# A change to a kernel

A Trainium2 kernel in Tile for eight cores. Each change is traced through the code before it is run; then its result is given, and at the end why.

## The inputs

From the reference program:

~~~python
kernel_name = 'mk_macaron_d1_jaxref_r8_7b21a2'
_drawn_inputs = setup_float32
def setup_float32(seed: int=0):
    np.random.seed(seed)
    _w = jnp.asarray
    def _L0_attn_setup():
        import jax, jax.numpy as jnp
        import numpy as np
        HIDDEN = 256
        N_HEADS = 16
        N_KV_HEADS = 4
        HEAD_DIM = 128
        THETA = 10000.0
        MASK_NEG = -2.3819763e+38
        def apply_rotary_emb(x, theta=THETA):
            B, S, H, D = x.shape
            half = D // 2
            freqs = 1.0 / theta ** (jnp.arange(0, D, 2, dtype=jnp.float32) / D)
            ang = jnp.arange(S, dtype=jnp.float32)[:, None] * freqs[None, :]
            cos = jnp.cos(ang)[None, :, None, :]
            sin = jnp.sin(ang)[None, :, None, :]
            xf = x.astype(jnp.float32)
            x1, x2 = (xf[..., :half], xf[..., half:])
            real = x1 * cos - x2 * sin
            imag = x1 * sin + x2 * cos
            return jnp.concatenate([real, imag], axis=-1).astype(x.dtype)
        key = jax.random.key(0)
        k1, k2, k3 = jax.random.split(key, 3)
        B, S = (2, 256)
        lim_qkv = 1.0 / np.sqrt(HIDDEN)
        lim_o = 1.0 / np.sqrt(N_HEADS * HEAD_DIM)
        x = jax.random.normal(k1, (B, S, HIDDEN), dtype=jnp.float32)
        Wqkv = jax.random.uniform(k2, (HIDDEN, (N_HEADS + 2 * N_KV_HEADS) * HEAD_DIM), minval=-lim_qkv, maxval=lim_qkv, dtype=jnp.float32)
        Wo = jax.random.uniform(k3, (N_HEADS * HEAD_DIM, HIDDEN), minval=-lim_o, maxval=lim_o, dtype=jnp.float32)
        return {'x': x, 'Wqkv': Wqkv, 'Wo': Wo}
    _L0_attn_in = _L0_attn_setup()
    def _L0_ffn_setup():
        import jax, jax.numpy as jnp
        import numpy as np
        B, T, D, F, E, K = (2, 128, 256, 96, 16, 2)
        key = jax.random.key(0)
        k0, k1, k2, k3, k4 = jax.random.split(key, 5)
        scale = 0.02
        return {'x': jax.random.normal(k0, (B, T, D), dtype=jnp.float32), 'router_w': jax.random.normal(k1, (D, E), dtype=jnp.float32) * scale, 'gate_w': jax.random.normal(k2, (E, D, F), dtype=jnp.float32) * scale, 'up_w': jax.random.normal(k3, (E, D, F), dtype=jnp.float32) * scale, 'down_w': jax.random.normal(k4, (E, F, D), dtype=jnp.float32) * scale}
    _L0_ffn_in = _L0_ffn_setup()
    _d = {'L0_attn_x': _L0_attn_in['x'], 'L0_attn_Wqkv': _L0_attn_in['Wqkv'], 'L0_attn_Wo': _L0_attn_in['Wo'], 'L0_ffn_router_w': _L0_ffn_in['router_w'], 'L0_ffn_gate_w': _L0_ffn_in['gate_w'], 'L0_ffn_up_w': _L0_ffn_in['up_w'], 'L0_ffn_down_w': _L0_ffn_in['down_w']}
    _x0 = _d['L0_attn_x']
    _d['L0_attn_x'] = jax.random.normal(jax.random.fold_in(jax.random.key(0), 1), (4, 512, 256), dtype=_x0.dtype)
    del _x0
    return _d
def setup_float32(seed=0):
    import zlib
    import numpy as np
    out = dict(_drawn_inputs(seed))
    spreads = {}
    factors = {'L0_ffn_router_w': 8.0,
     'L0_ffn_gate_w': 7.789,
     'L0_ffn_up_w': 7.719,
     'L0_ffn_down_w': 7.69}
    for name, (base, spread) in spreads.items():
        noise = np.random.default_rng([zlib.crc32(name.encode()), seed]).standard_normal(out[name].shape)
        drawn = base * np.exp(spread * noise) if base else spread * noise
        out[name] = jnp.asarray(drawn.astype(out[name].dtype))
    for name, factor in factors.items():
        out[name] = (out[name] * factor).astype(out[name].dtype)
    return out
def setup_inputs():
    return {k: jnp.asarray(v).astype(jnp.bfloat16) for k, v in setup_float32(0).items()}
~~~

## The kernel

This version passes the check below.

~~~python
import numpy as np
import ml_dtypes
from concourse import mybir, bass
from concourse.libnrt import PhysicalAddress
import concourse.replica_groups as rg
dt = mybir.dt
A = mybir.ActivationFunctionType
OP = mybir.AluOpType
F32, F16, BF = dt.float32, dt.float16, dt.bfloat16
PSUM = bass.MemoryType.PSUM
ENG = mybir.EngineType
def input_shard_spec():
    return {"L0_attn_x": (("core_a", "core_b"), None, None)}
def _tables():
    half = 64
    fr = 1.0 / 10000.0 ** (np.arange(0, 128, 2, dtype=np.float64) / 128)
    cs = np.zeros((2, 128, 2, 256), np.float32)
    bias = np.zeros((2, 128, 2), np.float32)
    for h in range(2):
        pos = np.concatenate([h * 128 + np.arange(128), (3 - h) * 128 + np.arange(128)])
        ang = (pos[None, :].astype(np.float32) * fr[:, None].astype(np.float32)).astype(np.float64)
        c, s = np.cos(ang), np.sin(ang)
        cs[h, :half, 0] = c
        cs[h, half:, 0] = c
        cs[h, :half, 1] = -s
        cs[h, half:, 1] = s
        bias[h, :, 0] = 0.0 if h == 1 else -1e30
        bias[h, :, 1] = 0.0 if h == 0 else -1e30
    msk = np.zeros((2, 128, 2, 4, 128), np.float32)
    for h in range(2):
        blk = (h, 3 - h, 1 - h, 2 + h)
        for t in range(2):
            qp = blk[t] * 128 + np.arange(128)
            for i in range(4):
                kp = blk[i] * 128 + np.arange(128)
                msk[h, :, t, i] = np.where(kp[None, :] <= qp[:, None], 0.0, -1e30)
    sel = np.zeros((16, 4, 128), np.float32)
    for j in range(4):
        for p in range(128):
            e = 4 * j + p // 32
            sel[e, j, p] = 0.25
    perm = np.zeros((128, 128), np.float32)
    for d in range(128):
        perm[(d + 64) % 128, d] = 1.0
    return (cs.astype(ml_dtypes.bfloat16), bias, sel.astype(np.float16), np.eye(128, dtype=np.float16),
            perm.astype(ml_dtypes.bfloat16), msk.reshape(2, 128, 2, 512).astype(ml_dtypes.bfloat16))
def kernel(tc, ins, outs):
    nc = tc.nc
    x = ins["L0_attn_x"]
    wqkv_d, wo_d = ins["L0_attn_Wqkv"], ins["L0_attn_Wo"]
    rw_d, gw_d, uw_d, dw_d = (ins["L0_ffn_" + n] for n in ("router_w", "gate_w", "up_w", "down_w"))
    out = outs[0]
    cs_n, bias_n, sel_n, id_n, perm_n, msk_n = _tables()
    cs_d = nc.inline_tensor(cs_n, name="rope_cs")
    bias_d = nc.inline_tensor(bias_n, name="part_bias")
    sel_d = nc.inline_tensor(sel_n, name="sel_tab")
    perm_d = nc.inline_tensor(perm_n, name="perm_tab")
    msk_d = nc.inline_tensor(msk_n, name="mask_tab")
    id_d = nc.inline_tensor(id_n, name="ident_tab")
    from contextlib import ExitStack
    with ExitStack() as es:
        cst = es.enter_context(tc.tile_pool(name="cst", bufs=1))
        sm = es.enter_context(tc.tile_pool(name="sm", bufs=4))
        wk = es.enter_context(tc.tile_pool(name="wk", bufs=3))
        ps = es.enter_context(tc.tile_pool(name="ps", bufs=3, space=PSUM))
        gw = cst.tile([128, 2, 1536], BF, name="gw")
        uw = cst.tile([128, 2, 1536], BF, name="uw")
        def load_gu(eng, w, wd, j, k):
            eng.dma_start(out=w[:, k, j * 384:(j + 1) * 384].rearrange("d (e f) -> d e f", e=4),
                          in_=wd[4 * j:4 * j + 4, k * 128:(k + 1) * 128, :].rearrange("e d f -> d e f"))
        wz = cst.tile([128, 512], BF, name="wz")
        nc.vector.memset(wz[:], 0.0)
        hv = nc.vector.partition_id() % 2
        gat = [cst.tile([128, 8, 256], BF, name="gat%d" % t) for t in range(2)]
        xb4 = cst.tile([128, 4, 256], BF, name="xb4")
        xsrc = x[0].rearrange("(a p) d -> p a d", p=128)
        nc.sync.dma_start(out=xb4[:, 0:2], in_=xsrc[:, 0:2])
        nc.scalar.dma_start(out=xb4[:, 2:4], in_=xsrc[:, 2:4])
        ident = cst.tile([128, 128], F16, name="ident")
        nc.scalar.dma_start(out=ident[:], in_=id_d[:])
        load_gu(nc.sync, gw, gw_d, 0, 0)
        load_gu(nc.scalar, gw, gw_d, 0, 1)
        load_gu(nc.sync, uw, uw_d, 0, 0)
        load_gu(nc.sync, uw, uw_d, 0, 1)
        rw = cst.tile([128, 2, 16], BF, name="rw")
        nc.sync.dma_start(out=rw[:], in_=rw_d.rearrange("(k p) e -> p k e", p=128))
        for j in range(1, 4):
            for (w, wd) in ((gw, gw_d), (uw, uw_d)):
                for k in range(2):
                    load_gu(nc.sync, w, wd, j, k)
            if j == 1:
                sel = cst.tile([16, 4, 128], F16, name="sel")
                nc.sync.dma_start(out=sel[:], in_=sel_d[:])
        pid = nc.sync.partition_id()
        hh = pid % 2
        dw = cst.tile([128, 12, 256], BF, name="dw")
        for j in range(4):
            nc.sync.dma_start(out=dw[:, 3 * j:3 * j + 3],
                              in_=dw_d.rearrange("e f d -> (e f) d").rearrange("(j p c) d -> p j c d", j=4, c=3)[:, j])
        wqkv = cst.tile([128, 2, 3072], BF, name="wqkv")
        wsrc = wqkv_d.rearrange("(k p) f -> p k f", p=128)
        nc.sync.dma_start(out=wqkv[:, :, 2048:3072], in_=wsrc[:, :, 2048:3072])
        nc.sync.dma_start(out=wqkv[:, :, 0:1024], in_=wsrc[:, :, 0:1024])
        perm = cst.tile([128, 128], BF, name="perm")
        nc.sync.dma_start(out=perm[:], in_=perm_d[:])
        cs = cst.tile([128, 2, 256], BF, name="cs")
        nc.sync.dma_start(out=cs[:], in_=cs_d[bass.ds(hh, 1)].rearrange("o p a t -> (o p) a t"))
        pb = cst.tile([128, 2], F32, name="pb")
        nc.sync.dma_start(out=pb[:], in_=bias_d[bass.ds(hh, 1)].rearrange("o p a -> (o p) a"))
        nc.sync.dma_start(out=wqkv[:, :, 1024:2048], in_=wsrc[:, :, 1024:2048])
        wo = cst.tile([128, 16, 256], BF, name="wo")
        msk = cst.tile([128, 2, 512], BF, name="msk")
        def load_wo(a, b):
            nc.sync.dma_start(out=wo[:, a:b], in_=wo_d.rearrange("(h p) d -> p h d", p=128)[:, a:b])
        load_wo(0, 6)
        ones = cst.tile([128, 128], BF, name="ones")
        nhalf = cst.tile([128, 1], F32, name="nhalf")
        nc.gpsimd.memset(nhalf[:], -0.5)
        dmy = cst.tile([128, 1], F32, name="dmy")
        nc.scalar.activation(dmy[:], nhalf[:, 0:1], A.Silu)
        kv = [cst.tile([128, 1028], BF, name="kv%d" % t) for t in range(2)]
        kvp = [cst.tile([128, 1028], BF, name="kvp%d" % t) for t in range(2)]
        kT, vA, kTp, vAp = ([q[t][:, a:b].rearrange("p (g d) -> p g d", g=4) for t in range(2)]
                            for (q, a, b) in ((kv, 0, 512), (kv, 512, 1028), (kvp, 0, 512), (kvp, 512, 1028)))
        for t in range(2):
            nc.gpsimd.memset(vA[t][:, :, 128:129], 1.0)
        nc.gpsimd.memset(ones[:], 1.0)
        def pa(shape=(128, 512), d=F32, name="pa"):
            return ps.tile(list(shape), d, name=name, tag="pa")
        def pv(shape=(128, 512), d=F32, name="pv"):
            return ps.tile(list(shape), d, name=name, tag="pv")
        vcopy, acopy = nc.vector.tensor_copy, nc.scalar.copy
        def tsl(t):
            return slice(t * 128, (t + 1) * 128)
        xs = [xb4[:, bass.ds(hv, 1)].rearrange("p o d -> p (o d)"),
              xb4[:, bass.ds(3 - hv, 1)].rearrange("p o d -> p (o d)")]
        class Ln:
            def __init__(self, xin, add=None):
                self.x, self.add = xin, add
                self.t = {}
            def tile(self, pool, shape, d, name):
                if name not in self.t:
                    self.t[name] = pool.tile(shape, d, name=name)
                return self.t[name]
            def s0(self):
                nc.vector.tensor_tensor(self.x, self.add[0], self.add[1], op=OP.add)
            def s1(self):
                self.st = self.tile(sm, [128, 6], F32, "st")
                nc.vector.bn_stats(self.st[:], self.x)
            def s2(self):
                self.mv = self.tile(sm, [128, 2], F32, "mv")
                nc.vector.bn_aggr(self.mv[:], self.st[:])
            def s3(self):
                ve = self.tile(sm, [128, 1], F32, "ve")
                nc.vector.tensor_scalar(ve[:], self.mv[:, 1:2], 1e-5, None, OP.add)
                self.rs = self.tile(sm, [128, 1], F32, "rs")
                nc.gpsimd.tensor_tensor(self.rs[:], ve[:], nhalf[:], op=OP.pow)
            def s4(self):
                self.xm = self.tile(wk, [128, 256], F32, "xm")
                nc.vector.tensor_scalar(self.xm[:], self.x, self.mv[:, 0:1], None, OP.subtract)
            def a(self):
                if self.add:
                    self.s0()
                self.s1(); self.s2(); self.s3(); self.s4()
                return self
            def ab(self):
                if self.add:
                    self.s0()
                self.s1(); self.s2(); self.s3()
                return self
            def bb(self):
                self.hi = self.tile(wk, [128, 256], F16, "hi")
                nc.vector.tensor_scalar(self.hi[:], self.x, self.mv[:, 0:1], self.rs[:], OP.subtract, OP.mult)
                return self
            def b(self):
                self.hi = self.tile(wk, [128, 256], F16, "hi")
                nc.vector.tensor_scalar(self.hi[:], self.xm[:], self.rs[:], None, OP.mult)
                return self
            def c(self):
                self.lo = self.tile(wk, [128, 256], F16, "lo")
                nc.vector.scalar_tensor_tensor(self.lo[:], self.xm[:], self.rs[:], self.hi[:], OP.mult, OP.subtract)
                return self
        def tpose(src, xT, t, cp):
            tp = (pv if cp is vcopy else pa)(shape=(128, 2, 128), d=F16, name="tp")
            for k in range(2):
                nc.tensor.transpose(tp[:, k], src[:, k * 128:(k + 1) * 128], ident[:])
            cp(xT[:, :, tsl(t)], tp[:])
        class Moe:
            def __init__(self, nm):
                self.xT = cst.tile([128, 2, 256], F16, name="xT" + nm)
                self.lT = cst.tile([128, 2, 256], F16, name="lT" + nm)
                self.cT = cst.tile([16, 256], F16, name="cT" + nm)
                self.cb = [cst.tile([128, 4, 128], F16, name="cb%d%s" % (t, nm)) for t in range(2)]
                self.hs = {(t, j): cst.tile([128, 3, 128], F16, name="h%d%d%s" % (t, j, nm))
                           for t in range(2) for j in range(4)}
                self.ln, self.gu, self.su, self.ch = {}, {}, {}, {}
            def t_hi(self, t):
                tpose(self.ln[t].hi, self.xT, t, vcopy)
            def t_lo(self, t, cp):
                tpose(self.ln[t].lo, self.lT, t, cp)
            def router(self, tl, mid=None):
                n = len(tl)
                lg = pv(shape=(128, n, 16), name="lg")
                for q, t in enumerate(tl):
                    i = 0
                    for src in (self.xT, self.lT):
                        for k in range(2):
                            nc.tensor.matmul(lg[:, q], src[:, k, tsl(t)], rw[:, k], start=i == 0, stop=i == 3)
                            i += 1
                m8 = sm.tile([128, n, 8], F32, name="m8_%d" % n)
                for q in range(n):
                    nc.vector.max(m8[:, q], lg[:, q])
                ss = sm.tile([128, n, 1], F32, name="ss%d" % n)
                nc.vector.tensor_tensor(ss[:], m8[:, :, 0:1], m8[:, :, 1:2], op=OP.add)
                if mid:
                    mid()
                z = sm.tile([128, n, 16], F32, name="z%d" % n)
                nc.vector.scalar_tensor_tensor(z[:], lg[:], 2.0, ss[:].broadcast_to([128, n, 16]), OP.mult, OP.subtract)
                th = sm.tile([128, n, 16], F32, name="th%d" % n)
                nc.scalar.activation(th[:], z[:], A.Tanh, scale=0.5)
                mk = sm.tile([128, n, 16], F32, name="mk%d" % n)
                nc.vector.tensor_tensor(mk[:], lg[:], m8[:, :, 1:2].broadcast_to([128, n, 16]), op=OP.is_ge)
                ch = sm.tile([128, n, 16], F16, name="ch%d" % n)
                nc.vector.scalar_tensor_tensor(ch[:], th[:], 1.0, mk[:], OP.add, OP.mult)
                for q, t in enumerate(tl):
                    self.ch[t] = ch[:, q]
            def ctr(self, tl):
                n = len(tl)
                ct = pv(shape=(16, n, 128), d=F16, name="ct")
                for q, t in enumerate(tl):
                    nc.tensor.transpose(ct[:, q], self.ch[t], ident[:])
                nc.vector.tensor_copy(self.cT[:, tl[0] * 128:(tl[-1] + 1) * 128], ct[:].rearrange("p t q -> p (t q)"))
            def cbm(self, t, cp):
                c = (pv if cp is vcopy else pa)(shape=(128, 4, 128), name="cp")
                for j in range(4):
                    nc.tensor.matmul(c[:, j], sel[:, j], self.cT[:, tsl(t)], start=True, stop=True)
                cp(self.cb[t][:], c[:])
            def gum(self, t, j, mid=None):
                if (t, j) not in self.gu:
                    self.gu[t, j] = (pa(shape=(128, 3, 128), name="gp"), pv(shape=(128, 3, 128), name="up"))
                gp, up = self.gu[t, j]
                for (acc, w) in ((gp, gw), (up, uw)):
                    for c in range(3):
                        for k in range(2):
                            nc.tensor.matmul(acc[:, c], w[:, k, j * 384 + c:j * 384 + c + 382:3],
                                             self.xT[:, k, tsl(t)], start=k == 0, stop=k == 1)
                    if acc is gp and mid:
                        mid()
            def act(self, t, j):
                gp, up = self.gu[t, j]
                s = wk.tile([128, 3, 128], F32, name="s")
                nc.scalar.activation(s[:], gp[:], A.Silu)
                su = wk.tile([128, 3, 128], F16, name="su", bufs=8)
                nc.vector.tensor_tensor(su[:], s[:], up[:], op=OP.mult)
                self.su[t, j] = su
            def last(self, t, j):
                for c in range(3):
                    gp, up = pa(shape=(128, 128), name="gp1"), pv(shape=(128, 128), name="up1")
                    s = wk.tile([128, 128], F32, name="s1")
                    su = wk.tile([128, 128], F16, name="su1")
                    for (acc, w) in ((gp, gw), (up, uw)):
                        for k in range(2):
                            nc.tensor.matmul(acc[:], w[:, k, j * 384 + c:j * 384 + c + 382:3],
                                             self.xT[:, k, tsl(t)], start=k == 0, stop=k == 1)
                    nc.scalar.activation(s[:], gp[:], A.Silu)
                    nc.vector.tensor_tensor(su[:], s[:], up[:], op=OP.mult)
                    nc.vector.tensor_tensor(self.hs[t, j][:, c], su[:], self.cb[t][:, j], op=OP.mult)
            def hm(self, t, j, eng=None):
                (eng or nc.vector).tensor_tensor(self.hs[t, j][:], self.su[t, j][:],
                                                 self.cb[t][:, j:j + 1].broadcast_to([128, 3, 128]), op=OP.mult)
            def down(self, t, y, js):
                for j in js:
                    for c in range(3):
                        nc.tensor.matmul(y[:], self.hs[t, j][:, c], dw[:, 3 * j + c],
                                         start=(j == 0 and c == 0), stop=(j == 3 and c == 2))
        def ytile(t):
            return ps.tile([128, 256], F32, name="y%d" % t, tag="py", bufs=2)
        es.enter_context(tc.manual_schedule(engines={ENG.PE, ENG.DVE, ENG.Activation, ENG.Pool, ENG.SP}))
        x1 = cst.tile([128, 2, 256], F32, name="x1")
        aT = cst.tile([128, 2, 256], F16, name="aT")
        m = Moe("a")
        wps = ps.tile([128, 512], F32, name="warm", tag="py", bufs=2)
        def warm(*ns):
            for n in ns:
                nc.tensor.matmul(wps[:, 0:n], wz[:, 0:128], wz[:, 0:n], start=True, stop=True)
        warm(*(48,) * 88)
        l0, l1 = m.ln[0], m.ln[1] = Ln(xs[0]), Ln(xs[1])
        l0.a(); l1.s1(); l0.b(); l1.s2(); l1.s3(); l1.s4()
        m.t_hi(0)
        warm(512, 512)
        l1.b()
        m.gum(0, 0, lambda: m.t_hi(1))
        l0.c()
        m.act(0, 0)
        l1.c()
        m.gum(1, 0); m.act(1, 0)
        m.gum(0, 1, lambda: [m.t_lo(t, acopy) for t in range(2)])
        m.router([0, 1], lambda: m.act(0, 1))
        m.gum(1, 1); m.act(1, 1)
        m.gum(0, 2)
        m.ctr([0, 1])
        m.act(0, 2)
        m.gum(1, 2, lambda: (m.cbm(0, acopy), m.cbm(1, acopy)))
        m.hm(0, 0); m.hm(0, 1)
        m.hm(1, 0, nc.gpsimd); m.hm(1, 1, nc.gpsimd)
        m.hm(0, 2)
        m.act(1, 2)
        m.hm(1, 2, nc.gpsimd)
        m.gum(0, 3)
        m.act(0, 3)
        m.hm(0, 3)
        y = ytile(0)
        m.down(0, y, range(4))
        la = [Ln(x1[:, 0], (y[:], xs[0])), None]
        m.gum(1, 3)
        la[0].ab()
        m.act(1, 3)
        m.hm(1, 3)
        la[0].bb()
        nc.scalar.activation(dmy[:], m.su[1, 3][:, 0, 0:1], A.Exp, scale=0.0)
        y = ytile(1)
        m.down(1, y, range(4))
        tpose(la[0].hi, aT, 0, vcopy)
        la[1] = Ln(x1[:, 1], (y[:], xs[1]))
        groups = [list(range(8))]
        def target(base, r):
            return PhysicalAddress.from_phys(rg.logical_to_physical_core_id(base + r))
        kraw = cst.tile([128, 4, 256], BF, name="kraw")
        raw = [cst.tile([128, 16, 128], BF, name="raw%d" % t) for t in range(2)]
        rot = [cst.tile([128, 16, 128], BF, name="rot%d" % t) for t in range(2)]
        qT = [cst.tile([128, 16, 128], BF, name="qT%d" % t) for t in range(2)]
        qc = {}
        def Kp(t):
            kp = pa(shape=(128, 4, 128), name="kp")
            for g in range(4):
                for k in range(2):
                    c0 = 2048 + g * 128
                    nc.tensor.matmul(kp[:, g], wqkv[:, k, c0:c0 + 128], aT[:, k, tsl(t)], start=k == 0, stop=k == 1)
            nc.scalar.copy(kraw[:, :, tsl(t)], kp[:])
        def Vp(t):
            vp = pa(shape=(128, 4, 128), name="vp")
            for k in range(2):
                nc.tensor.matmul(vp[:], aT[:, k, tsl(t)], wqkv[:, k, 2560:3072], start=k == 0, stop=k == 1)
            nc.scalar.copy(vA[t][:, :, 0:128], vp[:])
        rps = {}
        def Kr(t):
            rps[t] = pv(shape=(128, 4, 128), name="rp")
            nc.tensor.matmul(rps[t][:], perm[:], kraw[:, :, tsl(t)], start=True, stop=True)
        kc = {}
        def Kc(t):
            kc[t] = wk.tile([128, 4, 128], BF, name="kc")
            nc.vector.tensor_tensor(kc[t][:], kraw[:, :, tsl(t)], cs[:, 0:1, tsl(t)].broadcast_to([128, 4, 128]), op=OP.mult)
        def Ks(t):
            ks = wk.tile([128, 4, 128], BF, name="ks")
            nc.vector.tensor_tensor(ks[:], rps[t][:], cs[:, 1:2, tsl(t)].broadcast_to([128, 4, 128]), op=OP.mult)
            nc.vector.tensor_tensor(kT[t], kc[t][:], ks[:], op=OP.add)
        def Qp(t, g):
            qp = pa(shape=(128, 4, 128), name="qp")
            for a in range(4):
                for k in range(2):
                    c0 = g * 512 + a * 128
                    nc.tensor.matmul(qp[:, a], wqkv[:, k, c0:c0 + 128], aT[:, k, tsl(t)], start=k == 0, stop=k == 1)
            nc.scalar.copy(raw[t][:, 4 * g:4 * g + 4], qp[:])
            if g % 2 == 1:
                hs = slice(8 * (g // 2), 8 * (g // 2) + 8)
                nc.sync.dma_start(out=rot[t][0:64, hs], in_=raw[t][64:128, hs])
                nc.sync.dma_start(out=rot[t][64:128, hs], in_=raw[t][0:64, hs])
        def Qc(t, f, eng=None):
            hs = slice(8 * f, 8 * f + 8)
            qc[t, f] = wk.tile([128, 8, 128], BF, name="qc", bufs=4)
            (eng or nc.vector).tensor_tensor(qc[t, f][:], raw[t][:, hs], cs[:, 0:1, tsl(t)].broadcast_to([128, 8, 128]), op=OP.mult)
        qs = {}
        def Qs(t, f):
            hs = slice(8 * f, 8 * f + 8)
            qs[t, f] = wk.tile([128, 8, 128], BF, name="qs")
            nc.vector.tensor_tensor(qs[t, f][:], rot[t][:, hs], cs[:, 1:2, tsl(t)].broadcast_to([128, 8, 128]), op=OP.mult)
        def Qa(t, f):
            hs = slice(8 * f, 8 * f + 8)
            nc.vector.tensor_tensor(qT[t][:, hs], qc[t, f][:], qs[t, f][:], op=OP.add)
        def Qf(t, f):
            Qs(t, f)
            Qa(t, f)
        atT = [cst.tile([128, 16, 128], BF, name="atT%d" % t) for t in range(2)]
        SC = 128.0 ** -0.5
        with tc.collective(replica_groups=groups, shared_outs=[kvp[0][:], kvp[1][:], gat[0][:], gat[1][:]], sems=6) as cc:
            def send(t):
                for arm in tc.SwitchCoreId([ENG.Pool], n=128):
                    me = arm.logical % 8
                    d = target(arm.logical - me, me ^ 1)
                    cc.remote_dma(out_ap=kvp[t][:], in_ap=kv[t][:], pid=d.pnc, routing_id=d.rid,
                                  dma_engine_mask=rg.get_dma_mask_from_physical(arm.pa.phys, d.phys),
                                  remote_sem=cc.sems[3 * t])
            Qp(0, 0); Qp(0, 1)
            la[1].ab().bb()
            Qc(0, 0, nc.gpsimd)
            Kp(0); Vp(0)
            Kc(0)
            Qp(0, 2)
            tpose(la[1].hi, aT, 1, vcopy)
            Kr(0)
            Ks(0)
            send(0)
            Qp(0, 3)
            load_wo(6, 12)
            Qs(0, 0)
            Qc(0, 1, nc.gpsimd)
            Kp(1); Vp(1)
            Kc(1)
            Qa(0, 0)
            Qp(1, 0)
            Kr(1)
            Ks(1)
            Qp(1, 1)
            send(1)
            Qp(1, 2)
            Qf(0, 1)
            Qp(1, 3)
            Qc(1, 0)
            load_wo(12, 16)
            nc.sync.dma_start(out=msk[:], in_=msk_d[bass.ds(hh, 1)].rearrange("o p t k -> (o p) t k"))
            for t in range(2):
                cc.wait_inc(cc.sems[3 * t], 16, acquire=[kvp[t][:]])
            BL = [(kT, vA, 0, 0, True, None), (kT, vA, 0, 1, False, None), (kT, vA, 1, 1, True, None),
                  (kTp, vAp, 0, 0, False, 0), (kTp, vAp, 0, 1, False, None), (kTp, vAp, 1, 1, False, 1)]
            x2 = cst.tile([128, 2, 256], F32, name="x2")
            m = Moe("b")
            pts, ans = {}, {}
            rall = [cst.tile([128, 16, 1], F32, name="rall%d" % t) for t in range(2)]
            LO, HI = 1e-25, 1e25
            bads = {}
            def flag(t):
                a = sm.tile([128, 16], F32, name="fa")
                r = rall[t][:].rearrange("p h o -> p (h o)")
                nc.vector.tensor_scalar(a[:], r, LO, None, OP.is_ge)
                ok = sm.tile([128, 16], BF, name="fok")
                nc.vector.scalar_tensor_tensor(ok[:], r, HI, a[:], OP.is_le, OP.mult)
                bads[t] = ok
            def flag2():
                fp = pv(shape=(1, 16), name="fp")
                for t in range(2):
                    nc.tensor.matmul(fp[:], ones[:, 0:1], bads[t][:], start=t == 0, stop=t == 1)
                tot = sm.tile([1, 1], F32, name="ftot")
                nc.vector.tensor_reduce(tot[:], fp[:], axis=mybir.AxisListType.X, op=OP.add)
                bad = sm.tile([1, 1], dt.int32, name="fbad")
                nc.vector.tensor_scalar(bad[:], tot[:], 4095.5, None, OP.is_lt)
                return bad
            def safe(t):
                if True:
                    k4 = wk.tile([128, 4, 4, 128], BF, name="k4", bufs=1)
                    for i, src in enumerate((kT[0], kT[1], kTp[0], kTp[1])):
                        nc.vector.tensor_copy(k4[:, :, i], src)
                    mx = sm.tile([128, 16], F32, name="mx")
                    for h in range(16):
                        sp = pa(name="sq")
                        nc.tensor.matmul(sp[:], qT[t][:, h], k4[:, h // 4].rearrange("p b k -> p (b k)"),
                                         start=True, stop=True)
                        sq = wk.tile([128, 512], F32, name="sqm", bufs=2)
                        nc.vector.tensor_tensor(sq[:], sp[:], msk[:, t], op=OP.add)
                        nc.vector.tensor_reduce(mx[:, h:h + 1], sq[:], axis=mybir.AxisListType.X, op=OP.max)
                    mb = sm.tile([128, 16], BF, name="mb")
                    nc.vector.tensor_copy(mb[:], mx[:])
                    mt = pv(shape=(16, 128), name="mt")
                    nc.tensor.matmul(mt[:], mb[:], ident[:], start=True, stop=True)
                    md = wk.tile([16, 16, 128], BF, name="md", bufs=1)
                    nc.vector.tensor_tensor(md[:], mt[:].rearrange("p (o q) -> p o q", o=1).broadcast_to([16, 16, 128]),
                                            ident[0:16, 0:16].rearrange("p (h o) -> p h o", o=1).broadcast_to([16, 16, 128]),
                                            op=OP.mult)
                    ns = [n for n in range(6) if BL[n][3] == t]
                    for g in range(4):
                        mp = pv(shape=(128, 4, 128), name="mp")
                        nc.tensor.matmul(mp[:], ones[0:16, :], md[:, 4 * g:4 * g + 4], start=True, stop=True)
                        ms = wk.tile([128, 4, 128], F32, name="ms", bufs=1)
                        nc.vector.tensor_copy(ms[:], mp[:])
                        o4 = pv(name="o4")
                        for i, n in enumerate(ns):
                            S(g, n, ms)
                            pt = pts[g, n][:].rearrange("p h q -> p (h q)")
                            nc.tensor.matmul(o4[:], BL[n][1][BL[n][2]][:, g, 0:128], pt,
                                             start=i == 0, stop=i == len(ns) - 1)
                        for n in ns[1:]:
                            nc.vector.tensor_tensor(pts[g, ns[0]][:], pts[g, ns[0]][:], pts[g, n][:], op=OP.add)
                        l4 = pv(name="l4")
                        nc.tensor.matmul(l4[:], ones[:], pts[g, ns[0]][:].rearrange("p h q -> p (h q)"),
                                         start=True, stop=True)
                        ri = wk.tile([128, 512], F32, name="ri", bufs=1)
                        nc.vector.reciprocal(ri[:], l4[:])
                        nc.vector.tensor_tensor(atT[t][:, 4 * g:4 * g + 4].rearrange("p h q -> p (h q)"), o4[:], ri[:],
                                                op=OP.mult)
                    ys = yo[t] if t == 1 else ytile(t)
                    for h in range(16):
                        nc.tensor.matmul(ys[:], atT[t][:, h], wo[:, h], start=h == 0, stop=h == 15)
                    if t == 0:
                        nc.vector.tensor_tensor(x2[:, t], ys[:], x1[:, t], op=OP.add)
            def S(g, n, md=None):
                kk, vv, bi, t, diag, bcol = BL[n]
                sp = pa(shape=(128, 4, 128), name="sp")
                nc.tensor.matmul(sp[:], kk[bi][:, g], qT[t][:, 4 * g:4 * g + 4], start=True, stop=True)
                if md is not None:
                    sd = wk.tile([128, 4, 128], F32, name="sqm", bufs=2)
                    nc.vector.tensor_tensor(sd[:], sp[:], md[:], op=OP.subtract)
                    sp = sd
                pt = wk.tile([128, 4, 128], BF, name="pt", bufs=16)
                if bcol is None:
                    nc.scalar.activation(pt[:], sp[:], A.Exp, scale=SC)
                else:
                    nc.scalar.activation(pt[:], sp[:], A.Exp, scale=SC, bias=pb[:, bcol:bcol + 1])
                if diag:
                    nc.gpsimd.affine_select(out=pt[:], in_=pt[:], pattern=[[0, 4], [1, 128]],
                                            compare_op=OP.is_ge, fill=0.0, base=0, channel_multiplier=-1)
                pts[g, n] = pt
            ops = {}
            def AVm(g, t, jp, tag="pv"):
                if jp == 0:
                    ans[g, t] = wk.tile([128, 4, 128], F16, name="an", bufs=5)
                ns = [n for n in range(6) if BL[n][3] == t]
                op = ops[g, t, jp] = ps.tile([128, 2, 129], F32, name="op", tag=tag, bufs=2 if tag == "py" else 3)
                for j in range(2):
                    for i, n in enumerate(ns):
                        nc.tensor.matmul(op[:, j], pts[g, n][:, 2 * jp + j], BL[n][1][BL[n][2]][:, g],
                                         start=i == 0, stop=i == len(ns) - 1)
            def rl(g, t, jp):
                return rall[t][:, 4 * g + 2 * jp:4 * g + 2 * jp + 2]
            def AVr(g, t, jp):
                nc.vector.reciprocal(rl(g, t, jp), ops[g, t, jp][:, :, 128:129])
            def AVn(g, t, jp, act=False):
                op, an = ops[g, t, jp], ans[g, t]
                if act:
                    for j in range(2):
                        nc.scalar.activation(an[:, 2 * jp + j], op[:, j, 0:128], A.Copy, scale=rl(g, t, jp)[:, j])
                else:
                    nc.vector.tensor_tensor(an[:, 2 * jp:2 * jp + 2], op[:, :, 0:128],
                                            rl(g, t, jp).broadcast_to([128, 2, 128]), op=OP.mult)
            def AV(g, t, jp, act=False):
                AVm(g, t, jp)
                AVr(g, t, jp)
                AVn(g, t, jp, act)
            def T(g, t, cp=vcopy):
                tp = (pv if cp is vcopy else pa)(shape=(128, 4, 128), d=F16, name="tp2")
                for j in range(4):
                    nc.tensor.transpose(tp[:, j], ans[g, t][:, j], ident[:])
                cp(atT[t][:, 4 * g:4 * g + 4], tp[:])
            yo = {}
            def O(t, hs):
                if t not in yo:
                    yo[t] = ytile(t)
                for h in hs:
                    nc.tensor.matmul(yo[t][:], atT[t][:, h], wo[:, h], start=h == 0, stop=h == 15)
            def AVf(g, t):
                AV(g, t, 0)
                AV(g, t, 1)
            S(0, 0); S(1, 0)
            S(0, 3); S(1, 3)
            S(2, 0); S(3, 0)
            Qc(1, 1, nc.gpsimd)
            AVm(0, 0, 0)
            S(2, 3)
            AVm(0, 0, 1)
            AVr(0, 0, 0)
            AVr(0, 0, 1)
            AVn(0, 0, 0)
            Qf(1, 0)
            AVm(1, 0, 0)
            S(3, 3)
            AVn(0, 0, 1, True)
            AVm(1, 0, 1, "py")
            AVr(1, 0, 0)
            AVr(1, 0, 1)
            AVn(1, 0, 0)
            AVn(1, 0, 1, True)
            AVm(2, 0, 0, "py")
            AVm(2, 0, 1)
            AVr(2, 0, 0)
            AVr(2, 0, 1)
            AVn(2, 0, 0)
            S(0, 1)
            AVm(3, 0, 0)
            AVn(2, 0, 1)
            AVm(3, 0, 1)
            AVr(3, 0, 0)
            AVr(3, 0, 1)
            AVn(3, 0, 0)
            S(0, 2)
            T(0, 0)
            AVn(3, 0, 1, True)
            S(0, 4)
            T(1, 0)
            T(2, 0)
            O(0, range(0, 4))
            T(3, 0)
            O(0, range(4, 8))
            S(0, 5)
            Qf(1, 1)
            flag(0)
            S(1, 1)
            O(0, range(8, 12))
            S(1, 2)
            S(1, 4)
            AV(0, 1, 0)
            S(1, 5)
            AV(0, 1, 1)
            S(2, 1)
            O(0, range(12, 16))
            m.ln[0] = Ln(x2[:, 0], (yo[0][:], x1[:, 0])).a()
            S(2, 2)
            AV(1, 1, 0)
            S(2, 4)
            T(0, 1, acopy)
            AV(1, 1, 1)
            m.ln[0].b()
            S(2, 5)
            O(1, range(0, 4))
            m.ln[0].c()
            S(3, 1)
            T(1, 1)
            m.t_hi(0)
            S(3, 2)
            AV(2, 1, 0)
            m.t_lo(0, vcopy)
            S(3, 4)
            AVm(2, 1, 1)
            m.router([0], lambda: (AVr(2, 1, 1), AVn(2, 1, 1)))
            S(3, 5)
            nc.scalar.activation(dmy[:], pts[3, 5][:, 0, 0:1], A.Silu, scale=0.0)
            O(1, range(4, 8))
            T(2, 1)
            m.ctr([0])
            AV(3, 1, 0)
            AVm(3, 1, 1)
            AVr(3, 1, 1)
            flag(1)
            AVn(3, 1, 1)
            O(1, range(8, 12))
            bad = flag2()
            T(3, 1)
            m.cbm(0, acopy)
            O(1, range(12, 16))
            v = nc.values_load(bad[0:1, 0:1], engines=(ENG.PE, ENG.Activation, ENG.DVE, ENG.Pool), min_val=0, max_val=1,
                               skip_runtime_bounds_check_because="is_lt gives 0 or 1")
            with tc.If(v > 0):
                safe(0)
                m.ln[0].add = None
                m.ln[0].a().b()
                m.t_hi(0)
                m.ln[0].c()
                m.t_lo(0, vcopy)
                m.router([0])
                m.ctr([0])
                m.cbm(0, vcopy)
                safe(1)
                nc.scalar.activation(dmy[:], m.ln[0].rs[:], A.Silu, scale=0.0)
            def fin2(t, y):
                nc.vector.tensor_tensor(gat[t][:, t], y[:], x2[:, t], op=OP.add)
                halves = ((range(1, 4), cc.sems[1 + t]), (range(4, 8), cc.sems[4 + t]))
                for arm in tc.SwitchCoreId([ENG.Pool], n=128):
                    me = arm.logical % 8
                    base = arm.logical - me
                    for q, (part, sem) in enumerate(halves):
                        if me == 0:
                            tot = 0
                            for r in part:
                                mk = rg.get_dma_mask_from_physical(target(base, r).phys, arm.pa.phys)
                                tot += bin(mk).count("1")
                            cc.wait_inc(sem, tot, acquire=[gat[t][:, 4 * q:4 * q + 4]])
                        elif me in part:
                            d = target(base, 0)
                            mk = rg.get_dma_mask_from_physical(arm.pa.phys, d.phys)
                            b, h = me // 2, me % 2
                            cc.remote_dma(out_ap=gat[t][:, 2 * b + (h if t == 0 else 1 - h)], in_ap=gat[t][:, t],
                                          pid=d.pnc, routing_id=d.rid, dma_engine_mask=mk, remote_sem=sem)
                with tc.If(pid == 0):
                    for q in range(2):
                        for i in range(2):
                            nc.sync.dma_start(out=out.rearrange("b (k p) d -> p k b d", p=128)[:, 2 * t + i, 2 * q:2 * q + 2],
                                              in_=gat[t][:, 4 * q + i:4 * q + 4:2])
            l1 = m.ln[1] = Ln(x2[:, 1], (yo[1][:], x1[:, 1]))
            m.gum(0, 0)
            l1.s0(); l1.s1()
            m.act(0, 0)
            l1.s2(); l1.s3(); l1.s4()
            m.gum(0, 1); m.act(0, 1)
            l1.b()
            m.hm(0, 0)
            m.gum(0, 2)
            m.act(0, 2)
            m.hm(0, 1)
            l1.c()
            m.gum(0, 3)
            m.t_hi(1)
            m.act(0, 3)
            m.hm(0, 2, nc.gpsimd); m.hm(0, 3, nc.gpsimd)
            y = ytile(0)
            m.down(0, y, [0, 1])
            m.t_lo(1, acopy)
            m.gum(1, 0, lambda: m.router([1]))
            m.act(1, 0)
            m.down(0, y, [2, 3])
            fin2(0, y)
            m.gum(1, 1, lambda: m.ctr([1]))
            m.act(1, 1)
            m.cbm(1, acopy)
            m.gum(1, 2)
            m.hm(1, 0); m.hm(1, 1)
            m.act(1, 2)
            m.hm(1, 2)
            m.last(1, 3)
            y = ytile(1)
            m.down(1, y, range(4))
            fin2(1, y)
~~~

## The check

Each version is built for the chip and then run in the instruction-level simulator with its race detector on. The run must end, and the outputs must be finite and agree with the reference within bounds. A version can fail by a data race, a semaphore race, a deadlock, NaN or inf, wrong values, a read of memory that it has not written, or a refusal by the build. The simulator fills memory that was never written with NaN and refuses most reads of bytes that still belong to an earlier tile. Tile gives a tile its slot at its first write; tiles of one tag take their slots in the order in which the code first writes them, while other ready work may be reordered; a deadlock over slots is found when the kernel is built.

## Change 1, to the kernel above

~~~diff
--- before.py
+++ after.py
@@ -151,10 +151,8 @@
                 self.mv = self.tile(sm, [128, 2], F32, "mv")
                 nc.vector.bn_aggr(self.mv[:], self.st[:])
             def s3(self):
-                ve = self.tile(sm, [128, 1], F32, "ve")
-                nc.vector.tensor_scalar(ve[:], self.mv[:, 1:2], 1e-5, None, OP.add)
                 self.rs = self.tile(sm, [128, 1], F32, "rs")
-                nc.gpsimd.tensor_tensor(self.rs[:], ve[:], nhalf[:], op=OP.pow)
+                nc.gpsimd.tensor_scalar(self.rs[:], self.mv[:, 1:2], 1e-5, -0.5, OP.add, OP.pow)
             def s4(self):
                 self.xm = self.tile(wk, [128, 256], F32, "xm")
                 nc.vector.tensor_scalar(self.xm[:], self.x, self.mv[:, 0:1], None, OP.subtract)
@@ -315,12 +313,13 @@
         m.gum(1, 3)
         la[0].ab()
         m.act(1, 3)
+        la[0].bb()
         m.hm(1, 3)
-        la[0].bb()
         nc.scalar.activation(dmy[:], m.su[1, 3][:, 0, 0:1], A.Exp, scale=0.0)
         y = ytile(1)
-        m.down(1, y, range(4))
+        m.down(1, y, [0, 1, 2])
         tpose(la[0].hi, aT, 0, vcopy)
+        m.down(1, y, [3])
         la[1] = Ln(x1[:, 1], (y[:], xs[1]))
         groups = [list(range(8))]
         def target(base, r):
~~~

### Trace

1. The hunks, in order.
 - Hunk 1, `s3`: drops the tile `ve` (pool `sm`, [128,1] F32) and its Vector add of 1e-5. Writes `rs` with one Pool `tensor_scalar` reading `mv[:, 1:2]`, immediates 1e-5 and -0.5, ops add then pow.
 - Hunk 2a: `la[0].bb()` moves ahead of `m.hm(1, 3)` on the Vector queue; touches `hi` (pool `wk`), `x1[:, 0]`, `mv`, `rs`, `hs[1,3]`.
 - Hunk 2b: `m.down(1, y, range(4))` splits into `[0, 1, 2]` and `[3]`, with `tpose(la[0].hi, aT, 0, vcopy)` between; touches the `py` bank, a `pv` bank, `aT[:, :, 0:128]`.

2. Are the operands of the new Pool instruction legal? `mv` is `sm` tile [128,2] F32 in SBUF and `rs` is SBUF F32; neither is PSUM, which Pool cannot reach. Both scalars are immediates, and the pow op already ran on Pool as a `tensor_tensor` with `nhalf`. The arithmetic is (var + 1e-5)^-0.5, the same value, fp32. Element count is 1 per partition. The remaining question is whether the builder accepts pow as the second op of a Pool `tensor_scalar`; the Trainium skill does not say, and no printed line rejects it.

3. Who else used `ve` or `nhalf`? `ve` is local to `s3`, and `self.t["ve"]` is looked up nowhere else. `nhalf` still feeds `nc.scalar.activation(dmy[:], nhalf[:, 0:1], A.Silu)`, so its memset keeps a reader.

4. Does `mv` stay ordered? `bn_aggr` on Vector writes `mv`; Pool reads it. Tile derives that cross-engine wait from the tile access. `mv` has four `sm` slots under tag `mv`. Ln objects in order: l0, l1, la0, la1, m.ln[0] of "b", l1 of "b": six first writes. The fifth reuses slot 0, from l0, whose last readers (`s4` Vector, Pool `s3`) are traced long before. The added Pool reader joins the release set. The call inside the If repeats on the same Ln object, whose `tile` returns the cached tile, so it takes no new slot.

5. Can Pool order deadlock? Under manual order, Pool's `s3` sits where its old pow sat, so its queue sequence is unchanged. For la[0].ab(), Pool queue ahead holds `hm(1, 2)`, whose inputs are `su[1,2]` and `cb[1]`, both from earlier instructions. No cycle.

6. Hunk 2a: does `bb` before `hm(1, 3)` read ready data? `ab()` was traced earlier: s0 writes `x1[:, 0]`, s1, s2 and s3 follow. `bb` waits on Pool's `rs`; Pool needs only `mv` and prior `hm(1,2)`, not `hm(1,3)`. `hi` tag: wk bufs 3; l0, l1, la0 take slots 0, 1, 2, with no reuse. `act(1, 3)` stays in front of `hm(1,3)`, so `su[1,3]` is written. `hm(1,3)` writes `hs[1,3]`, read only by `down` with j = 3. That closes the hunk.

7. Hunk 2b, accumulation: `start=(j == 0 and c == 0)` fires once in the first call, `stop=(j == 3 and c == 2)` once in the second. Group of 12 matmuls: nine, two transposes, three. Does a transpose disturb the open group? A 2-byte transpose clears its own bank's bits; `tp` is `pv`, `y` is `py`, and two live tiles never share a bank. Banks: pa 3 + pv 3 + py 2 = 8, so the partial sum survives.

8. Slots: `tp` is a `pv` tile. Order of `pv` before it: `up` for (0,3), then `up` for (1,3), then `tp`. Nothing else enters `pv` between, as before; three slots, and the slot's previous tile is `up` (1,2), read by `act(1, 2)`, earlier on Vector. `y` for t=1 takes the second `py` slot from `warm`/ytile rotation: wps, y0, y1; y1 replaces wps, whose writers are earlier on PE.

9. PE/Vector cycle? PE: down j0..2, two transposes (need `hi`, Vector `bb`), down j3 (needs `hm(1,3)`). Vector: bb, hm(1,3), then `vcopy` of `tp`. Vector's `hm(1,3)` waits on `act(1,3)`, whose PE source `gum(1,3)` is ahead. `bb` needs y0 from `down(0)`, also ahead. No back edge.

10. Does `la[1]` see the whole sum? `la[1].ab()` is called after `Qp(0, 1)`, past `down(1, y, [3])`, so its `s0` read waits on the last matmul. `Qp(0,0)` reads `aT` after the vcopy, order intact.

11. Weighing: every data and slot question closes. The riskiest access is the Pool read of `mv[:, 1:2]`, closed by the `bn_aggr` write and Tile's tracked dependency; some doubt stays on the acceptance of add/pow on Pool. The forecast is a pass.

Verdict before the run: it passes the check (chance of passing: 88 in 100).

### Result

The version was refused by the build.

~~~text
AssertionError: tensor_scalar on nc.gpsimd: op0=add and op1=pow must each be one of bypass, add, subtract, mult, max, min, is_equal, is_gt, is_ge, is_le, is_lt, the Pool engine's TENSOR_SCALAR op set (neuron-cc: NCC_IXCG966 "Instruction engine check failed (Pool)"; a bit-vector op pair is a Vector-engine-only form there, NCC_IBIR766). not_equal and the bit-vector ops run on nc.vector.tensor_scalar; divide, pow, mod and abs_max on neither engine's tensor_scalar
~~~

## Trying a fix

The message refuses a `tensor_scalar` on `nc.gpsimd` with `op0=add` and `op1=pow`. Of the two, `add` is in the printed Pool set and `pow` is not; `pow` is on neither engine's `tensor_scalar`. The one line with that pair is the new one in `s3`. Step 2 left its acceptance open and step 11 weighed it as a small doubt. The kernel before the change took `pow` through a Pool `tensor_tensor` with `nhalf`, a form that passed. A repair must send `pow` through that form and still spare the Vector add and the tile `ve`: Pool adds 1e-5 into `rs`, then raises `rs` in place. Restoring the Vector add would also build, but would undo the aim of the hunk. No other printed `tensor_scalar` uses `pow`.

~~~diff
--- before.py
+++ after.py
@@ -153,5 +153,6 @@
             def s3(self):
                 self.rs = self.tile(sm, [128, 1], F32, "rs")
-                nc.gpsimd.tensor_scalar(self.rs[:], self.mv[:, 1:2], 1e-5, -0.5, OP.add, OP.pow)
+                nc.gpsimd.tensor_scalar(self.rs[:], self.mv[:, 1:2], 1e-5, None, OP.add)
+                nc.gpsimd.tensor_tensor(self.rs[:], self.rs[:], nhalf[:], op=OP.pow)
             def s4(self):
                 self.xm = self.tile(wk, [128, 256], F32, "xm")
~~~

The Pool `tensor_scalar` now carries only `add`, which the message lists, and `pow` returns to the `tensor_tensor` that built before. The new risk is the Pool read of `rs` just after the Pool write; both cover the same partitions, and Tile tracks the dependency. No tile or slot is added. The split `down` keeps its sum in a `py` bank while the transposes use `pv`, so a hidden second fault looks unlikely. A pass is expected. Chance of passing: 90 in 100.

The patched version passed the check.

The run confirms that `pow` as an op of the Pool `tensor_scalar` was the fault and that Pool accepts `add` alone followed by the `tensor_tensor` power in place; the patched version was not run on a chip. The patch cures the fault. It gives up the fusion into one Pool instruction and keeps Vector free of the add. Hunk 2 passed along with it.

## Why change 1 failed

The rule comes from the message: each op of a `tensor_scalar` on a given engine must be in that engine's set for that instruction. Before the change the power was a `tensor_tensor` whose exponent was the tensor `nhalf`, filled with -0.5, so this set never applied to it. The refusal concerns the form of one instruction; operand values, slots and ordering play no part.

On a chip. The build refuses this version, so no program exists and nothing reaches a chip.

The trace in hindsight. Step 2 reached the deciding line and did not settle it. It argued that "the pow op already ran on Pool as a `tensor_tensor` with `nhalf`", carrying a permission from one instruction form to another. It then noted that "no printed line rejects it", and step 11 turned that open question into a forecast of a pass. An absent rule was taken as leave.

The original `s3` held a hint: it spends a Vector add, a tile `ve` and a tile `nhalf` to obtain a power with a constant exponent, and no `tensor_scalar` in that kernel uses `OP.pow`. That is suggestive only; the op list itself comes from the message.

Step 8 has a slip without effect. `wps`, y0 and y1 rotate through two `py` slots, so y1 takes the first slot, that of `wps`, and not the second. Its statement that y1 replaces `wps` is right, and so is its `pv` order, by which `tp` takes the slot of `up` (1,2). For hunk 2, steps 6, 7 and 9 agree with the patched version, which keeps that hunk and passes.

To carry over. When a change puts an op into a `tensor_scalar`, by fusing instructions or otherwise, check each op against the set that the chosen engine takes for `tensor_scalar`; that the same engine takes the op in a `tensor_tensor`, as Pool takes pow here, does not show that its `tensor_scalar` takes it.
